# A change to a kernel

A Trainium2 kernel in raw Bass. Each change is traced through the code before it is run; then its result is given, and at the end why.

## The inputs

From the reference program:

~~~python
kernel_name = 'mk_hybrid_d1_jaxref_r8_c79df8'
~~~

The reference program's inputs, by name, type and shape:

~~~text
L0_attn_a_x: float32 [2, 1024, 128]
L0_attn_a_Wq: float32 [128, 128]
L0_attn_a_bq: float32 [128]
L0_attn_a_Wk: float32 [128, 128]
L0_attn_a_bk: float32 [128]
L0_attn_a_Wv: float32 [128, 128]
L0_attn_a_bv: float32 [128]
L0_attn_a_Wo: float32 [128, 128]
L0_attn_a_bo: float32 [128]
L0_attn_b_w_qkv: float32 [128, 384]
L0_attn_b_b_qkv: float32 [384]
L0_attn_b_w_out: float32 [128, 128]
L0_attn_b_b_out: float32 [128]
L0_ffn_expert_sel: float32 [64, 128]
L0_ffn_keys: float32 [64, 128, 128]
L0_ffn_values: float32 [64, 128, 128]
~~~

## The kernel

This version passes the check below. Parts that the changes do not touch are left out, as marked.

~~~python
from contextlib import ExitStack
import concourse.bass as bass
from concourse import mybir
P = 128
ALU = mybir.AluOpType
ACT = mybir.ActivationFunctionType
AX = mybir.AxisListType.X
F32 = mybir.dt.float32
BF16 = mybir.dt.bfloat16
I32 = mybir.dt.int32
U32 = mybir.dt.uint32
TOP = 4
HEADS = 16
DH = 8
NEG = -1e30
LN_EPS = 1e-5
K_SIG, K_TANH, K_RELU = 0.2, 0.15, 0.1
SAT = 17.5
def hybrid_kernel(nc, x_in, Wq, bq, Wk, bk, Wv, bv, Wo, bo, w_qkv, b_qkv, w_out, b_out,
                  expert_sel, keys, values, out):
    B, T, D = x_in.shape
    E, _, F = keys.shape
    NT = T // P
    assert D == P and F == P and NT == 8 and E == 64 and B == 2
    TILES = (T * TOP + E * (P - 1)) // P
    GT = 4
    RING = 4
    GROUPS = -(-TILES // (RING * GT)) * RING
    SLOTS = GROUPS * GT * P
    HG = 4
    UNITS = HEADS // HG
    W = 512
    PARTS = 3
    BIAS0 = PARTS * PARTS * DH
    SC_B = DH ** -0.5
    x_v = x_in.rearrange("b (t p) d -> b p t d", p=P)
    out_v = out.rearrange("b (t p) d -> b p t d", p=P)
    STORES = 3 * PARTS - 1
    LOADS = 2 * PARTS + 1
    ALL = B * UNITS
    xbuf = [nc.dram_tensor(f"expert_in{b}", [SLOTS, D], F32, kind="Internal").ap() for b in range(B)]
    ybuf = [nc.dram_tensor(f"expert_out{b}", [SLOTS, D], F32, kind="Internal").ap() for b in range(B)]
    qk_dram = nc.dram_tensor("qk_parts", [B, 2, HEADS, 2 * PARTS - 1, DH, T], BF16, kind="Internal").ap()
    ctx = ExitStack()
    with ctx:
        def sb(name, shape, dt=F32):
            return ctx.enter_context(nc.sbuf_tensor(name, shape, dt))
        sems = {}
        def sem(name):
            if name not in sems:
                sems[name] = ctx.enter_context(nc.semaphore(name))
            return sems[name]
# ... lines 53 to 59 left out
        before = sb("before", [P, P], BF16)
# ... lines 61 to 94 left out
        tile_expert = sb("tile_expert", [1, B, P], I32)
        pos = sb("pos", [P, NT, E])
        prod = sb("prod", [P, 2, NT, E])
        mask2 = prod[:, 0].rearrange("p t e -> p (t e)").bitcast(BF16).rearrange("p (t j e) -> p t j e", t=NT, j=2)
        slot_f = sb("slot_f", [P, TOP, NT])
        slot = sb("slot", [P, B, TOP, NT], I32)
        xg = [sb(f"xg{r}", [P, GT, D])[:] for r in range(2)] + [prod[:, r].rearrange("p t e -> p (t e)").rearrange("p (j d) -> p j d", j=GT) for r in range(2)]
        xgT = sb("xgT", [P, 2, GT * P])
        wk = sb("wk", [P, 2, GT, F])
        hT = sb("hT", [P, 2, GT * P])
        wraw = hT[:].rearrange("p r n -> p (r n)")[:, 0:5 * P].rearrange("p (i n) -> p i n", i=5)
        yt = [sb(f"yt{r}", [P, GT * D])[:] for r in range(2)]
        oh_f = onehot[:].rearrange("p t j e -> p (t j e)").bitcast(F32)
        yt += [oh_f[:, r * GT * D:(r + 1) * GT * D] for r in range(2)]
        yg = sb("yg", [P, TOP, NT, D])
        SCR = 15104
        scr = sb("attention", [P, SCR])
        at = [0]
        def part(n, dt=F32):
            k = n * (2 if dt == BF16 else 4) // 4
            v = scr[:, at[0]:at[0] + k]
            at[0] += k
            assert at[0] <= SCR, at[0]
            return v if dt == F32 else v.bitcast(dt)
# ... lines 119 to 121 left out
        th1 = part(2 * T).rearrange("p (r n) -> p r n", r=2)
        th2 = part(2 * T).rearrange("p (r n) -> p r n", r=2)
        pr = part(2 * T).rearrange("p (r n) -> p r n", r=2)
        pT = part(2 * T).rearrange("p (r n) -> p r n", r=2)
        mx, nb, rs, rr = part(NT), part(NT), part(NT), part(NT)
        at[0] = 0
        qst = part(2 * HG * T, BF16).rearrange("p (r h n) -> p r h n", r=2, h=HG)
        kst = part(2 * HG * T, BF16).rearrange("p (r h n) -> p r h n", r=2, h=HG)
        at_ring = at[0]
        pex = part(2 * HG * W).rearrange("p (r n) -> p r n", r=2)
        at_after = at[0]
        at[0] = at_ring
        qk_parts = [[part(T, BF16) for _ in range(PARTS)] for _ in range(2)]
        rest = part(T)
        assert at[0] <= at_after
        at[0] = at_after
        vaug_flat = part(B * NT * HEADS * (DH + 1)).rearrange("p (n c) -> p n c", c=DH + 1)
        vaug = vaug_flat.rearrange("p (b t h) c -> p b t h c", b=B, t=NT)
        att = yg[:, 0]
        av_sb = yg[:, 1, 0:W // D, :].rearrange("p t d -> p (t d)")
        mxp = part(2 * HG * NT).rearrange("p (c h t) -> p c h t", c=2, h=HG)
        mT = part(P)
        mparts = [part(P, BF16) for _ in range(PARTS)]
        rec = part(NT * HG).rearrange("p (t h) -> p t h", h=HG)
        zrow = part(P, BF16)
        q32, k32 = hT[:].rearrange("p r n -> p (r n)"), xgT[:].rearrange("p r n -> p (r n)")
        attT = pex[:, 0, 0:T]
        ps = ctx.enter_context(nc.psum_tensor("ps", [P, 8, W], F32))
        def banks(a, n=1):
            return ps[:, a:a + n, :].rearrange("p b n -> p (b n)")
        block = ctx.enter_context(nc.Block())
        PHASES = [("a", 0, 0), ("r", 0, 0), ("a", 0, 1), ("r", 0, 1), ("f", 0, 0), ("f", 0, 1),
                  ("c", 0, 0), ("p", 1, 0), ("c", 0, 1), ("p", 1, 1), ("m", 1, 0),
                  ("u", 1, 0), ("r", 1, 0), ("u", 1, 1), ("r", 1, 1),
                  ("f", 1, 0), ("f", 1, 1), ("c", 1, 0), ("c", 1, 1)]
        def leave(name):
            return sem(f"{name}_left")
        def enter(eng, name, i):
            if i:
                for other in ("pe", "act", "dve"):
                    if other != name:
                        eng.wait_ge(sem(f"{other}_left"), i)
        def norm_no(i):
            return sum(kind in "apr" for kind, _, _ in PHASES[:i])
        def inst(L, b):
            return 2 * L + b
        STEPS = [(0, kt) for kt in range(4)] + [(1, 0)] + [(1, kt) for kt in range(4, 8)] + [(1, kt) for kt in range(1, 4)]
        NS = len(STEPS)
        LAST = [s for s in range(NS) if s + 1 == NS or STEPS[s + 1][0] != STEPS[s][0]]
        def step_cols(s):
            c, kt = STEPS[s]
            q0 = max(kt * P, c * W)
            return q0, (c + 1) * W - q0
        def in_bank(w):
            return min(HG, W // w)
        def chunks(s):
            k = min(HG, 2 * in_bank(step_cols(s)[1]))
            return [range(h, h + k) for h in range(0, HG, k)]
        def chunks_before(s):
            return sum(len(chunks(k)) for k in range(s))
        NCH = chunks_before(NS)
        PIECES = []
        for qt in range(NT):
            for c in range(qt * P // W + 1):
                w = min(W, (qt + 1) * P - c * W)
                PIECES += [(range(h, h + in_bank(w)), qt, c, w) for h in range(0, HG, in_bank(w))]
        NP = len(PIECES)
        FEED = range(1, 10)
        S_NEG = FEED[-1]
        def pieces_of(s):
            if s not in FEED:
                return range(0)
            cols = [step_cols(k)[1] for k in FEED]
            total = sum(len(hs) * w for hs, _, _, w in PIECES)
            at, acc = [0], 0
            for k in FEED:
                acc += step_cols(k)[1]
                n = at[-1]
                while n < NP and sum(len(hs) * w for hs, _, _, w in PIECES[:n + 1]) * sum(cols) <= acc * total:
                    n += 1
                at.append(n)
            at[-1] = NP
            return range(at[s - FEED[0]], at[s - FEED[0] + 1])
        @block.sync
        def _(sp):
# ... lines 207 to 228 left out
            def ffn(L, b):
# ... lines 230 to 234 left out
                def load(g, r):
                    sp.dma_start(xg[r], xr[bass.ds(g, 1)].rearrange("a p j d -> (a p) j d")).then_inc(sem(f"xg_loaded{r}"), 16)
                for r in range(RING):
                    if b:
# ... lines 239 to 244 left out
            def store_parts(b):
                for i in range(2):
                    for p in range(PARTS):
                        sp.wait_ge(sem("part_ready"), (b * 2 + i) * PARTS + p + 1)
                        for k in range(p, 2 * PARTS - 1 if i else PARTS, PARTS):
                            sp.dma_start(qk_dram[b, i, :, k], qk_parts[i][p]).then_inc(sem("parts_stored"), 16)
            def load_unit(U):
                b, u = divmod(U, UNITS)
                r = U % 2
                hs = slice(u * HG, (u + 1) * HG)
                if U >= 2:
                    sp.wait_ge(sem("scores_issued"), NCH * (U - 1))
                for k in range(PARTS):
                    rows = slice(k * PARTS * DH, (k + 1) * PARTS * DH)
                    sp.dma_start(qst[rows, r], qk_dram[b, 0, hs, 0:PARTS].rearrange("h p d n -> (p d) h n")).then_inc(sem(f"qk_loaded{r}"), 16)
                    sp.dma_start(kst[rows, r], qk_dram[b, 1, hs, k:k + PARTS].rearrange("h p d n -> (p d) h n")).then_inc(sem(f"qk_loaded{r}"), 16)
                sp.dma_start(qst[BIAS0:BIAS0 + PARTS, r].rearrange("p h (t q) -> p (h t) q", q=P),
                             zrow[0:PARTS, :].unsqueeze(1).to_broadcast([PARTS, HG * NT, P])).then_inc(sem(f"qk_loaded{r}"), 16)
            def maxima(U):
                r = U % 2
                sp.wait_ge(sem("max_parts"), U + 1)
                for p in range(PARTS):
                    sp.dma_start(qst[BIAS0 + p:BIAS0 + p + 1, r].rearrange("a h (t q) -> a (h t) q", q=P),
                                 mparts[p][0:HG * NT, :]).then_inc(sem(f"max_loaded{r}"), 16)
            for i, (kind, L, b) in enumerate(PHASES):
                if kind == "f":
                    ffn(L, b)
                if kind == "p":
                    store_parts(b)
                    sp.wait_ge(sem("parts_stored"), 16 * STORES * (b + 1))
                    if b == 0:
                        sp.wait_ge(sem("stacks_cleared"), 1)
                        load_unit(0)
                        load_unit(1)
                if kind == "m":
                    maxima(0)
                if kind == "u":
                    for U in range(b * UNITS, (b + 1) * UNITS):
                        if U + 1 < ALL:
                            maxima(U + 1)
                        if U + 2 < ALL:
                            load_unit(U + 2)
                if kind == "c" and L == 1:
                    sp.wait_ge(sem("combined"), inst(L, b) + 1)
                    sp.dma_start(out_v[b], x[:, b]).then_inc(sem("out_stored"), 16)
            sp.wait_ge(sem("out_stored"), 16 * B)
        @block.gpsimd
        def _(pool):
# ... lines 293 to 300 left out
            g.memset(mask_kq[:], 0.0).then_inc(made, 1)
            pool.wait_ge(made, 7)
            for m, op, fill, cm in ((ident, ALU.not_equal, 1.0, 1), (identb, ALU.not_equal, 1.0, 1),
                                    (before, ALU.is_gt, 0.0, -1), (upto, ALU.is_ge, 0.0, -1),
# ... lines 305 to 308 left out
            def scatter(L, b):
                pool.wait_ge(sem("slots_ready"), inst(L, b) + 1)
                if L == 0:
                    pool.wait_ge(sem("xbuf_zeroed"), 16 * B * (SLOTS * D // P // (TOP * NT * D)))
                for t in range(NT):
                    for j in range(TOP):
                        g.indirect_dma_start(xbuf[b], bass.IndirectOffsetOnAxis(ap=slot[:, b, j, t:t + 1], axis=0),
                                             xn[:, b, t, :], None).then_inc(sem(f"scattered{b}"), 16)
            def gather(L, b):
                n = inst(L, b)
                for r in range(RING):
                    pool.wait_ge(sem(f"y_stored{r}"), 16 * (GROUPS // RING) * (n + 1))
                if n:
                    pool.wait_ge(sem("combined"), n)
                for j in range(TOP):
                    for t in range(NT):
                        g.indirect_dma_start(yg[:, j, t, :], None, ybuf[b],
                                             bass.IndirectOffsetOnAxis(ap=slot[:, b, j, t:t + 1], axis=0)).then_inc(sem(f"gathered{j}"), 16)
            for kind, L, b in PHASES:
                if kind == "r":
                    scatter(L, b)
                if kind == "f":
                    gather(L, b)
        @block.scalar
        def _(act):
            a = nc.scalar
            def norm(n):
                act.wait_ge(sem("xnT_ps"), 2 * n + 1)
                a.copy(xnT[:, 0:W], banks(4)).then_inc(sem("xnT_ready"), 1)
            def attn_a(b):
                act.wait_ge(sem("a_proj_ps"), 3 * b + 1)
                a.activation(qT, banks(0, 2), ACT.Identity, bias=bcol[:, 0:1]).then_inc(sem("a_proj"), 1)
                act.wait_ge(sem("a_proj_ps"), 3 * b + 3)
                a.activation(vT, banks(4, 2), ACT.Identity, bias=bcol[:, 2:3]).then_inc(sem("a_vT"), 1)
                def tanhs(i):
                    n, r = b * NT + i, i % 2
                    act.wait_ge(sem("a_scores"), n + 1)
                    if i >= 2:
                        act.wait_ge(sem("a_theta"), n - 1)
                    a.activation(th1[:, r], banks(2 * r, 2), ACT.Tanh).then_inc(sem("tanh_ready"), 1)
                    a.activation(th2[:, r], banks(2 * r, 2), ACT.Tanh, scale=0.5).then_inc(sem("tanh_ready"), 1)
                def probs(i):
                    n, r = b * NT + i, i % 2
                    act.wait_ge(sem("a_theta"), n + 1)
                    if i >= 2:
                        act.wait_ge(sem("a_pT_ps"), 2 * (n - 1))
                    a.activation(pr[:, r], th2[:, r], ACT.Exp, scale=K_RELU, bias=nb[:, i:i + 1],
                                 accum_out=rs[:, i:i + 1]).then_inc(sem("a_probs"), 1)
                def pT_evac(i):
                    n, r = b * NT + i, i % 2
                    if i >= 2:
                        act.wait_ge(sem("a_out_ps"), n - 1)
                    for c in range(2):
                        act.wait_ge(sem("a_pT_ps"), 2 * n + c + 1)
                        a.copy(pT[:, r, c * W:(c + 1) * W], banks(4 + c)).then_inc(sem("a_pT"), 1)
                tanhs(0)
                tanhs(1)
                probs(0)
                pT_evac(0)
                for i in range(NT - 1):
                    probs(i + 1)
                    if i + 2 < NT:
                        tanhs(i + 2)
                    pT_evac(i + 1)
            def route(L, b):
                n = inst(L, b)
                act.wait_ge(sem("top_ready"), n + 1)
                a.activation(eg[:], top[:, :, 0:TOP], ACT.Exp, scale=-1.0).then_inc(sem("gate_exp"), 1)
            def ffn(L, b):
                G0 = inst(L, b) * GROUPS
                def xT(g, r, late):
                    act.wait_ge(sem("xgT_ps"), G0 + g + 1)
                    if late:
                        act.wait_ge(sem("h_ps"), G0 + g - 1)
                    a.copy(xgT[:, r], banks(r)).then_inc(sem("xgT_ready"), 1)
                yv = ybuf[b].rearrange("(g j p) d -> g p j d", j=GT, p=P)
                def y(g, r, k):
                    act.wait_ge(sem("y_ps"), G0 + g + 1)
                    if k is not None:
                        act.wait_ge(sem(f"y_stored{r}"), 16 * (inst(L, b) * (GROUPS // RING) + k))
                    a.copy(yt[r], banks(4 + r % 2)).then_inc(sem("y_ready"), 1)
                def store(g, r):
                    act.wait_ge(sem("y_ready"), G0 + g + 1)
                    act.dma_start(yv[bass.ds(g, 1)].rearrange("a p j d -> (a p) j d"),
                                  yt[r].rearrange("p (j d) -> p j d", j=GT)).then_inc(sem(f"y_stored{r}"), 16)
                first = 0 if inst(L, b) else None
                for g in range(RING + 2):
# ... lines 396 to 409 left out
            def project_b(b):
                act.wait_ge(sem("b_proj_ps"), 3 * b + 1)
                a.activation(q32, banks(0, 2), ACT.Identity, bias=bcol[:, 3:4]).then_inc(sem("b_q32"), 1)
                act.wait_ge(sem("b_proj_ps"), 3 * b + 2)
                a.activation(k32, banks(2, 2), ACT.Identity, bias=bcol[:, 4:5]).then_inc(sem("b_k32"), 1)
            def units(b):
                for U in range(b * UNITS, (b + 1) * UNITS):
                    for s in range(NS):
                        w = step_cols(s)[1]
                        if U == 0 and s == 0:
                            act.wait_ge(sem("parts_stored"), 16 * STORES * B)
                        if U * NS + s >= 2:
                            act.wait_ge(sem("pv_done"), U * NS + s - 1)
                        for j, hs in enumerate(chunks(s)):
                            n = U * NCH + chunks_before(s) + j
                            act.wait_ge(sem("scores_issued"), n + 1)
                            k = min(len(hs), in_bank(w))
                            nb_ = len(hs) // k
                            a.activation(pex[:, s % 2, hs[0] * w:(hs[0] + len(hs)) * w].rearrange("p (b n) -> p b n", b=nb_),
                                         ps[:, 2 * (n % 2):2 * (n % 2) + nb_, 0:k * w], ACT.Exp, scale=SC_B).then_inc(sem("b_exp"), 1)
                act.wait_ge(sem("attT_ps"), b + 1)
                a.copy(attT, banks(0, 2)).then_inc(sem("attT"), 1)
            for i, (kind, L, b) in enumerate(PHASES):
# ... lines 433 to 439 left out
        def _(dve):
            v = nc.vector
            chain = [0]
            def link(ins):
                chain[0] += 1
                ins.then_inc(sem("dve_chain"), 1)
                dve.wait_ge(sem("dve_chain"), chain[0])
# ... lines 447 to 489 left out
                def finish(i):
                    n = b * NT + i
                    dve.wait_ge(sem("a_probs"), n + 1)
                    link(v.reciprocal(rr[:, i:i + 1], rs[:, i:i + 1]))
                    dve.wait_ge(sem("a_out_ps"), n + 1)
                    v.scalar_tensor_tensor(x[:, b, i, :], banks(6 + i % 2)[:, 0:D], rr[:, i:i + 1], xb[:, i, :],
                                           ALU.mult, ALU.add).then_inc(sem("a_done"), 1)
# ... lines 497 to 503 left out
            def route(L, b):
                n = inst(L, b)
                dve.wait_ge(sem("logits_ps"), n + 1)
                link(v.tensor_scalar(lg[:], banks(6).rearrange("p (t e) -> p t e", e=E), SAT, None, ALU.min))
                for t in range(NT):
                    ins = v.max(top[:, t, :], lg[:, t, :])
                link(ins)
                dve.sem_inc(sem("top_ready"), 1)
                for t in range(NT):
                    ins = v.max_index(topi[:, t, :], top[:, t, :], lg[:, t, :])
                link(ins)
                link(v.tensor_copy(topf[:], topi[:, :, 0:TOP]))
                for t in range(NT):
                    ins = v.tensor_tensor(onehot[:, t], iota_f[:, 0:E].unsqueeze(1).to_broadcast([P, TOP, E]),
                                          topf[:, t, :].unsqueeze(2).to_broadcast([P, TOP, E]), ALU.is_equal)
                link(ins)
                link(v.tensor_tensor(mask2, onehot[:, :, 0:2, :], onehot[:, :, 2:4, :], ALU.add))
                v.tensor_tensor(mask[:], mask2[:, :, 0], mask2[:, :, 1], ALU.add).then_inc(sem("mask_ready"), 1)
                dve.wait_ge(sem("gate_exp"), n + 1)
                link(v.tensor_scalar(eg1[:], eg[:], 1.0, None, ALU.add))
                v.reciprocal(gates[:, b], eg1[:])
                dve.wait_ge(sem("count_ps"), n + 1)
                link(v.tensor_scalar(cnt_i[:], ps[0:E, 0, 0:1], float(P - 1), None, ALU.add))
                link(v.tensor_scalar(tls_i[:], cnt_i[:], 7, None, ALU.arith_shift_right))
                link(v.tensor_copy(tls[:], tls_i[:]))
                v.tensor_copy(tlsB[:], tls[:].to_broadcast([E, P])).then_inc(sem("tiles_ready"), 1)
                dve.wait_ge(sem("base_ps"), n + 1)
                v.tensor_copy(endt[:], ps[0:E, 1, 0:1])
                link(v.tensor_scalar(base[:], ps[:, 2, 0:E], float(P), None, ALU.mult))
                v.tensor_scalar(cmp[:], iota_f[0:E, :], endt[:], None, ALU.is_ge).then_inc(sem("ended_ready"), 1)
                link(v.tensor_tensor(pos[:], banks(7).rearrange("p (t e) -> p t e", e=E),
                                     base[:].unsqueeze(1).to_broadcast([P, NT, E]), ALU.add))
                for j in range(TOP):
                    link(v.tensor_tensor(prod[:, j % 2], onehot[:, :, j, :], pos[:], ALU.mult))
                    ins = v.tensor_reduce(slot_f[:, j, :], prod[:, j % 2], AX, ALU.add)
                link(ins)
                v.tensor_copy(slot[:, b], slot_f[:]).then_inc(sem("slots_ready"), 1)
                dve.wait_ge(sem("expert_ps"), n + 1)
                v.tensor_scalar(tile_expert[:, b, :], ps[0:1, 3, 0:P], float(E - 1), None, ALU.min).then_inc(sem("tile_experts"), 1)
                if b == B - 1:
                    dve.wait_ge(sem("tile_experts"), n + 1)
                    dve.sem_inc(sem("routings_left"), 1)
            def ffn(L, b):
# ... lines 547 to 557 left out
                def relu(g, r, late):
                    dve.wait_ge(sem("h_ps"), G0 + g + 1)
                    if late:
                        dve.wait_ge(sem("y_ps"), G0 + g - 1)
                    v.tensor_scalar(hT[:, r], banks(2 + r), 0.0, None, ALU.max).then_inc(sem("hT_ready"), 1)
                weights(0, 0, False)
                weights(1, 1, False)
# ... lines 565 to 583 left out
                        v.scalar_tensor_tensor(x[:, b, t, :], yg[:, j, t, :], gates[:, b, t, j:j + 1], x[:, b, t, :],
                                               ALU.mult, ALU.add).then_inc(sem("combine_step"), 1)
                dve.wait_ge(sem("combine_step"), NT * TOP * (n + 1))
                dve.sem_inc(sem("combined"), 1)
            def project_b(b):
                if b == 0:
                    for r in range(2):
                        v.memset(qst[:, r], 0.0)
                        v.memset(kst[:, r], 0.0)
                    v.memset(zrow, 0.0)
                    link(v.memset(vaug_flat[:, :, DH:DH + 1], 1.0))
                    for r in range(2):
                        ins = v.memset(kst[64:96, r], 1.0)
                    link(ins)
                    dve.sem_inc(sem("stacks_cleared"), 1)
                v.tensor_tensor(x[:, b], x[:, b], brow[:, 2:3, :].to_broadcast([P, NT, D]), ALU.add)
                if b:
                    dve.wait_ge(sem("parts_stored"), 16 * STORES * b)
                for i, (name, full) in enumerate((("b_q32", q32), ("b_k32", k32))):
                    dve.wait_ge(sem(name), b + 1)
                    hi, mid, lo = qk_parts[i]
                    for k, (dst, src) in enumerate(((hi, full), (mid, rest))):
                        link(v.tensor_copy(dst, src))
                        dve.sem_inc(sem("part_ready"), 1)
                        if k == 0:
                            link(v.tensor_tensor(rest, full, hi, ALU.subtract))
                    v.tensor_tensor(lo, rest, mid, ALU.subtract).then_inc(sem("part_ready"), 1)
                    dve.wait_ge(sem("part_ready"), (b * 2 + i + 1) * PARTS)
                dve.wait_ge(sem("b_proj_ps"), 3 * b + 3)
                v.tensor_tensor(vaug[:, b, :, :, 0:DH],
                                banks(6, 2).rearrange("p (t h d) -> p t h d", t=NT, h=HEADS),
                                brow[:, 1, :].rearrange("p (h d) -> p h d", d=DH).unsqueeze(1).to_broadcast([P, NT, HEADS, DH]),
                                ALU.add)
            def piece(U, k):
                hs, qt, c, w = PIECES[k]
                n = U * NP + k
                dve.wait_ge(sem("max_ps"), n + 1)
                v.reduce_max(mxp[:, c, hs[0]:hs[0] + len(hs), qt:qt + 1].rearrange("p h a -> p (h a)"),
                             banks(5 + n % 2)[:, 0:len(hs) * w].rearrange("p (h n) -> p h n", n=w), AX).then_inc(sem("max_read"), 1)
            def negate(U):
                dve.wait_ge(sem("max_read"), (U + 1) * NP)
                h2 = W // P
                link(v.tensor_tensor(mxp[:, 0, :, h2:], mxp[:, 0, :, h2:], mxp[:, 1, :, h2:], ALU.max))
                link(v.tensor_scalar(mxp[:, 0], mxp[:, 0], -1.0, None, ALU.mult))
                dve.sem_inc(sem("max_ready"), 1)
            def max_split(U):
                dve.wait_ge(sem("maxT_ps"), U + 1)
                if U:
                    dve.wait_ge(sem(f"max_loaded{(U - 1) % 2}"), 16 * PARTS * ((U - 1) // 2 + 1))
                m = HG * NT
                src = ps[0:m, 7, 0:P]
                link(v.tensor_copy(mparts[0][0:m], src))
                link(v.tensor_tensor(mT[0:m], src, mparts[0][0:m], ALU.subtract))
                link(v.tensor_copy(mparts[1][0:m], mT[0:m]))
                link(v.tensor_tensor(mparts[2][0:m], mT[0:m], mparts[1][0:m], ALU.subtract))
                dve.sem_inc(sem("max_parts"), 1)
            def first_maxima():
                for k in range(NP):
                    piece(0, k)
                negate(0)
                max_split(0)
            def units(b):
                for t in range(UNITS * NS + 4):
                    u, s = divmod(t, NS)
                    U = b * UNITS + u
# ... lines 649 to 655 left out
                    if 0 <= e < UNITS * NS and e % NS in LAST:
                        n = (b * UNITS + e // NS) * len(LAST) + LAST.index(e % NS)
                        dve.wait_ge(sem("pv_done"), b * UNITS * NS + e + 1)
                        if n:
                            dve.wait_ge(sem("avT_ps"), n)
                        v.tensor_copy(av_sb, banks(4)).then_inc(sem("av_ready"), 1)
                    e = t - 3
                    if 0 <= e < UNITS * NS and e % NS in LAST:
                        c = LAST.index(e % NS)
                        eu = e // NS
                        n = (b * UNITS + eu) * len(LAST) + c
                        dve.wait_ge(sem("avT_ps"), n + 1)
                        q = W // P
                        src = banks(7).rearrange("p (t h c) -> p t h c", t=q, h=HG)
                        link(v.reciprocal(rec[:, 0:q, :], src[:, :, :, DH]))
                        dst = att[:, c * q:(c + 1) * q, eu * HG * DH:(eu + 1) * HG * DH].rearrange("p t (h d) -> p t h d", d=DH)
                        v.tensor_tensor(dst, src[:, :, :, 0:DH], rec[:, 0:q, :].unsqueeze(3).to_broadcast([P, q, HG, DH]),
# ... lines 673 to 685 left out
        def _(pe):
            def mm(o, lhsT, rhs, start=True, stop=True, **kw):
                return nc.tensor.matmul(o, lhsT, rhs, start=start, stop=stop, **kw)
            pe.wait_ge(sem("const_made"), 14)
# ... lines 690 to 694 left out
            def norm(n, b):
                for t in range(NT):
                    pe.wait_ge(sem("xn_ready"), n * NT + t + 1)
                    ins = nc.tensor.transpose(banks(4, 2)[:, t * P:(t + 1) * P], xn[:, b, t, :], ident[:])
                    if t % 4 == 3:
                        ins.then_inc(sem("xnT_ps"), 1)
                pe.wait_ge(sem("xnT_ready"), 2 * (n + 1))
            def project(o, w):
                for c in range(T // W):
                    ins = mm(banks(o + c), w, xnT[:, c * W:(c + 1) * W])
                return ins
            def attn_a(b):
# ... lines 707 to 711 left out
                ins.then_inc(sem("a_vp_ps"), 1)
                def scores(i):
                    n = b * NT + i
                    if i == 0:
                        pe.wait_ge(sem("a_proj"), 2 * (b + 1))
                    if i >= 2:
                        pe.wait_ge(sem("tanh_ready"), 2 * (n - 1))
                        pe.wait_ge(sem("a_relu"), n - 1)
                    for c in range(2):
                        ins = mm(banks(2 * (i % 2) + c), qT[:, i * P:(i + 1) * P], kT[:, c * W:(c + 1) * W])
                    ins.then_inc(sem("a_scores"), 1)
                def transposes(i):
                    n = b * NT + i
                    pe.wait_ge(sem("a_probs"), n + 1)
                    if i:
                        pe.wait_ge(sem("a_pT"), 2 * n)
                    for k in range(NT):
                        ins = nc.tensor.transpose(banks(4, 2)[:, k * P:(k + 1) * P], pr[:, i % 2, k * P:(k + 1) * P], ident[:])
                        if k % 4 == 3:
                            ins.then_inc(sem("a_pT_ps"), 1)
                def product(i):
                    n = b * NT + i
                    pe.wait_ge(sem("a_pT"), 2 * (n + 1))
                    if i == 0:
                        pe.wait_ge(sem("a_vp"), b + 1)
                    if i >= 2:
                        pe.wait_ge(sem("a_done"), n - 1)
                    for k in range(NT):
                        ins = mm(banks(6 + i % 2)[:, 0:D], pT[:, i % 2, k * P:(k + 1) * P], vp[:, k, :], k == 0, k == NT - 1)
                    ins.then_inc(sem("a_out_ps"), 1)
                scores(0)
                scores(1)
                transposes(0)
                for i in range(NT):
                    if i + 2 < NT:
                        scores(i + 2)
                    product(i)
                    if i + 1 < NT:
                        transposes(i + 1)
            def route(L, b):
                n = inst(L, b)
                for t in range(NT):
                    ins = mm(banks(6)[:, t * E:(t + 1) * E], xnT[:, t * P:(t + 1) * P], wT[:, 4, 0:E])
                ins.then_inc(sem("logits_ps"), 1)
                pe.wait_ge(sem("mask_ready"), n + 1)
                for t in range(NT):
                    ins = mm(ps[0:E, 0, 0:1], mask[:, t, :], onesb[:, 0:1], t == 0, t == NT - 1)
                ins.then_inc(sem("count_ps"), 1)
                for t in range(NT):
                    o = banks(7)[:, t * E:(t + 1) * E]
                    mm(o, before[:], mask[:, t, :], True, t == 0)
                    for k in range(t):
                        mm(o, onesb[:], mask[:, k, :], False, k == t - 1)
                pe.wait_ge(sem("tiles_ready"), n + 1)
                mm(ps[0:E, 1, 0:1], upto[0:E, 0:E], tls[:])
                mm(ps[:, 2, 0:E], tlsB[:], before[0:E, 0:E]).then_inc(sem("base_ps"), 1)
                pe.wait_ge(sem("ended_ready"), n + 1)
                mm(ps[0:1, 3, 0:P], onesb[0:E, 0:1], cmp[:]).then_inc(sem("expert_ps"), 1)
            def ffn(L, b):
                m = inst(L, b)
# ... lines 772 to 816 left out
            def project_b(b):
                project(0, wqkv[:, 0:D]).then_inc(sem("b_proj_ps"), 1)
                project(2, wqkv[:, D:2 * D]).then_inc(sem("b_proj_ps"), 1)
                for t in range(NT):
                    ins = mm(banks(6, 2)[:, t * D:(t + 1) * D], xnT[:, t * P:(t + 1) * P], wqkv[:, 2 * D:3 * D])
                ins.then_inc(sem("b_proj_ps"), 1)
            def piece(U, k):
                hs, qt, c, w = PIECES[k]
                n = U * NP + k
                if k == 0:
                    pe.wait_ge(sem(f"qk_loaded{U % 2}"), 16 * LOADS * (U // 2 + 1))
                if n >= 2:
                    pe.wait_ge(sem("max_read"), n - 1)
                diag = c == qt * P // W
                for i, h in enumerate(hs):
                    o = banks(5 + n % 2)[:, i * w:(i + 1) * w]
                    ins = mm(o, qst[:, U % 2, h, qt * P:(qt + 1) * P], kst[:, U % 2, h, c * W:c * W + w], True, not diag)
                    if diag:
                        ins = mm(o[:, w - P:w], identb[:], mask_qk[:], False, True)
                ins.then_inc(sem("max_ps"), 1)
            bank7 = {"maxT": 0, "avT": 0}
            def bank7_free():
                if bank7["maxT"]:
                    pe.wait_ge(sem("max_parts"), bank7["maxT"])
                if bank7["avT"]:
                    pe.wait_ge(sem("att_ready"), bank7["avT"])
            def maxT(U):
                pe.wait_ge(sem("max_ready"), U + 1)
                bank7_free()
                nc.tensor.transpose(ps[0:HG * NT, 7, 0:P], mxp[:, 0].rearrange("p h t -> p (h t)"), ident[:]).then_inc(sem("maxT_ps"), 1)
                bank7["maxT"] += 1
            def first_maxima():
                for k in range(NP):
                    piece(0, k)
                maxT(0)
            def score(U, s, j, hs):
                n = U * NCH + chunks_before(s) + j
                if s == 0 and j == 0:
                    pe.wait_ge(sem(f"max_loaded{U % 2}"), 16 * PARTS * (U // 2 + 1))
                if n >= 2:
                    pe.wait_ge(sem("b_exp"), n - 1)
                c, kt = STEPS[s]
                q0, w = step_cols(s)
                diag = kt * P >= c * W
                for i, h in enumerate(hs):
                    k = i % in_bank(w)
                    o = banks(2 * (n % 2) + i // in_bank(w))[:, k * w:(k + 1) * w]
                    ins = mm(o, kst[:, U % 2, h, kt * P:(kt + 1) * P], qst[:, U % 2, h, q0:q0 + w], True, not diag)
                    if diag:
                        ins = mm(o[:, 0:P], identb[:], mask_kq[:], False, True)
                ins.then_inc(sem("scores_issued"), 1)
            def weigh(U, s):
                b, u = divmod(U, UNITS)
                c, kt = STEPS[s]
                q0, w = step_cols(s)
                pe.wait_ge(sem("b_exp"), U * NCH + chunks_before(s + 1))
                if kt == 0:
                    k = U * len(LAST) + c
                    if k:
                        pe.wait_ge(sem("av_ready"), k)
                for h in range(HG):
                    ins = mm(ps[32 * h:32 * h + DH + 1, 4, q0 - c * W:q0 - c * W + w], vaug[:, b, kt, u * HG + h, :],
                             pex[:, s % 2, h * w:(h + 1) * w], kt == 0, s in LAST, tile_position=(0, 32 * h), skip_group_check=True)
                ins.then_inc(sem("pv_done"), 1)
            def units(b):
                for t in range(UNITS * NS + 4):
                    u, s = divmod(t, NS)
                    U = b * UNITS + u
                    feeds = u < UNITS and U + 1 < ALL
                    ks = pieces_of(s) if feeds else range(0)
                    if u < UNITS:
                        groups = chunks(s)
                        for j, hs in enumerate(groups):
                            score(U, s, j, hs)
                            for k in ks[j * len(ks) // len(groups):(j + 1) * len(ks) // len(groups)]:
                                piece(U + 1, k)
                    if 1 <= t <= UNITS * NS:
                        weigh(b * UNITS + (t - 1) // NS, (t - 1) % NS)
                    e = t - 3
                    if 0 <= e < UNITS * NS and e % NS in LAST:
                        pe.wait_ge(sem("av_ready"), (b * UNITS + e // NS) * len(LAST) + LAST.index(e % NS) + 1)
                        bank7_free()
                        for k in range(W // P):
                            ins = nc.tensor.transpose(banks(7)[:, k * P:(k + 1) * P], av_sb[:, k * P:(k + 1) * P], ident[:])
                        ins.then_inc(sem("avT_ps"), 1)
                        bank7["avT"] += 1
                    if feeds and s == S_NEG + 1:
                        maxT(U + 1)
                pe.wait_ge(sem("att_ready"), (b + 1) * UNITS * len(LAST))
                for t in range(NT):
                    ins = nc.tensor.transpose(banks(0, 2)[:, t * P:(t + 1) * P], att[:, t, :], ident[:])
# ... lines 908 to 919 left out
_INS = ['L0_attn_a_x', 'L0_attn_a_Wq', 'L0_attn_a_bq', 'L0_attn_a_Wk', 'L0_attn_a_bk', 'L0_attn_a_Wv', 'L0_attn_a_bv',
        'L0_attn_a_Wo', 'L0_attn_a_bo', 'L0_attn_b_w_qkv', 'L0_attn_b_b_qkv', 'L0_attn_b_w_out', 'L0_attn_b_b_out',
        'L0_ffn_expert_sel', 'L0_ffn_keys', 'L0_ffn_values']
def kernel(**inputs):
# ... lines 924 to 929 left out
    for name in _INS:
        a = _np.ascontiguousarray(inputs[name])
        arrays[f"in_{name}"] = a
        args.append(nc.dram_tensor(f"in_{name}", a.shape, _mybir.dt.from_np(a.dtype), kind="ExternalInput").ap())
    o = nc.dram_tensor("out_x", inputs['L0_attn_a_x'].shape, _mybir.dt.float32, kind="ExternalOutput").ap()
# ... lines 935 to 938 left out
~~~

## The check

Each version is built for the chip and then run in the instruction-level simulator with its race detector on. The run must end, and the outputs must be finite and agree with the reference within bounds. A version can fail by a data race, a semaphore race, a deadlock, NaN or inf, wrong values, a read of memory that it has not written, or a refusal by the build. The simulator fills memory that was never written with NaN and refuses most reads of bytes that still belong to an earlier tile.

## Change 1, to the kernel above

~~~diff
--- before.py
+++ after.py
@@ -98,12 +98,14 @@
         mask2 = prod[:, 0].rearrange("p t e -> p (t e)").bitcast(BF16).rearrange("p (t j e) -> p t j e", t=NT, j=2)
         slot_f = sb("slot_f", [P, TOP, NT])
         slot = sb("slot", [P, B, TOP, NT], I32)
-        xg = [sb(f"xg{r}", [P, GT, D])[:] for r in range(2)] + [prod[:, r].rearrange("p t e -> p (t e)").rearrange("p (j d) -> p j d", j=GT) for r in range(2)]
-        xgT = sb("xgT", [P, 2, GT * P])
-        wk = sb("wk", [P, 2, GT, F])
+        exp_a = sb("expert_bufs_a", [P, 4, GT * D])
+        exp_b = sb("expert_bufs_b", [P, 4, GT * D])
+        xg = [exp_a[:, r].rearrange("p (j d) -> p j d", d=D) for r in range(2)] + [prod[:, r].rearrange("p t e -> p (t e)").rearrange("p (j d) -> p j d", j=GT) for r in range(2)]
+        xgT = exp_b[:, 0:2]
+        wk = exp_b[:, 2:4].rearrange("p r (j f) -> p r j f", f=F)
         hT = sb("hT", [P, 2, GT * P])
         wraw = hT[:].rearrange("p r n -> p (r n)")[:, 0:5 * P].rearrange("p (i n) -> p i n", i=5)
-        yt = [sb(f"yt{r}", [P, GT * D])[:] for r in range(2)]
+        yt = [exp_a[:, 2 + r] for r in range(2)]
         oh_f = onehot[:].rearrange("p t j e -> p (t j e)").bitcast(F32)
         yt += [oh_f[:, r * GT * D:(r + 1) * GT * D] for r in range(2)]
         yg = sb("yg", [P, TOP, NT, D])
@@ -125,8 +127,12 @@
         pT = part(2 * T).rearrange("p (r n) -> p r n", r=2)
         mx, nb, rs, rr = part(NT), part(NT), part(NT), part(NT)
         at[0] = 0
-        qst = part(2 * HG * T, BF16).rearrange("p (r h n) -> p r h n", r=2, h=HG)
-        kst = part(2 * HG * T, BF16).rearrange("p (r h n) -> p r h n", r=2, h=HG)
+        qst2 = part(2 * HG * T, BF16).rearrange("p (r h n) -> p r h n", r=2, h=HG)
+        kst2 = part(2 * HG * T, BF16).rearrange("p (r h n) -> p r h n", r=2, h=HG)
+        stack3 = [e[:].rearrange("p r n -> p (r n)").bitcast(BF16).rearrange("p (h n) -> p h n", h=HG) for e in (exp_a, exp_b)]
+        QRING = 3
+        qst = [qst2[:, 0], qst2[:, 1], stack3[0]]
+        kst = [kst2[:, 0], kst2[:, 1], stack3[1]]
         at_ring = at[0]
         pex = part(2 * HG * W).rearrange("p (r n) -> p r n", r=2)
         at_after = at[0]
@@ -144,14 +150,14 @@
         mparts = [part(P, BF16) for _ in range(PARTS)]
         rec = part(NT * HG).rearrange("p (t h) -> p t h", h=HG)
         zrow = part(P, BF16)
-        q32, k32 = hT[:].rearrange("p r n -> p (r n)"), xgT[:].rearrange("p r n -> p (r n)")
+        q32, k32 = hT[:].rearrange("p r n -> p (r n)"), xgT.rearrange("p r n -> p (r n)")
         attT = pex[:, 0, 0:T]
         ps = ctx.enter_context(nc.psum_tensor("ps", [P, 8, W], F32))
         def banks(a, n=1):
             return ps[:, a:a + n, :].rearrange("p b n -> p (b n)")
         block = ctx.enter_context(nc.Block())
         PHASES = [("a", 0, 0), ("r", 0, 0), ("a", 0, 1), ("r", 0, 1), ("f", 0, 0), ("f", 0, 1),
-                  ("c", 0, 0), ("p", 1, 0), ("c", 0, 1), ("p", 1, 1), ("m", 1, 0),
+                  ("c", 0, 0), ("p", 1, 0), ("m", 1, 0), ("c", 0, 1), ("p", 1, 1),
                   ("u", 1, 0), ("r", 1, 0), ("u", 1, 1), ("r", 1, 1),
                   ("f", 1, 0), ("f", 1, 1), ("c", 1, 0), ("c", 1, 1)]
         def leave(name):
@@ -165,7 +171,7 @@
             return sum(kind in "apr" for kind, _, _ in PHASES[:i])
         def inst(L, b):
             return 2 * L + b
-        STEPS = [(0, kt) for kt in range(4)] + [(1, 0)] + [(1, kt) for kt in range(4, 8)] + [(1, kt) for kt in range(1, 4)]
+        STEPS = [(1, kt) for kt in range(8)] + [(0, kt) for kt in range(4)]
         NS = len(STEPS)
         LAST = [s for s in range(NS) if s + 1 == NS or STEPS[s + 1][0] != STEPS[s][0]]
         def step_cols(s):
@@ -186,7 +192,7 @@
                 w = min(W, (qt + 1) * P - c * W)
                 PIECES += [(range(h, h + in_bank(w)), qt, c, w) for h in range(0, HG, in_bank(w))]
         NP = len(PIECES)
-        FEED = range(1, 10)
+        FEED = range(0, 9)
         S_NEG = FEED[-1]
         def pieces_of(s):
             if s not in FEED:
@@ -250,21 +256,21 @@
                             sp.dma_start(qk_dram[b, i, :, k], qk_parts[i][p]).then_inc(sem("parts_stored"), 16)
             def load_unit(U):
                 b, u = divmod(U, UNITS)
-                r = U % 2
+                r = U % QRING
                 hs = slice(u * HG, (u + 1) * HG)
-                if U >= 2:
-                    sp.wait_ge(sem("scores_issued"), NCH * (U - 1))
+                if U >= QRING:
+                    sp.wait_ge(sem("scores_issued"), NCH * (U - QRING + 1))
                 for k in range(PARTS):
                     rows = slice(k * PARTS * DH, (k + 1) * PARTS * DH)
-                    sp.dma_start(qst[rows, r], qk_dram[b, 0, hs, 0:PARTS].rearrange("h p d n -> (p d) h n")).then_inc(sem(f"qk_loaded{r}"), 16)
-                    sp.dma_start(kst[rows, r], qk_dram[b, 1, hs, k:k + PARTS].rearrange("h p d n -> (p d) h n")).then_inc(sem(f"qk_loaded{r}"), 16)
-                sp.dma_start(qst[BIAS0:BIAS0 + PARTS, r].rearrange("p h (t q) -> p (h t) q", q=P),
+                    sp.dma_start(qst[r][rows], qk_dram[b, 0, hs, 0:PARTS].rearrange("h p d n -> (p d) h n")).then_inc(sem(f"qk_loaded{r}"), 16)
+                    sp.dma_start(kst[r][rows], qk_dram[b, 1, hs, k:k + PARTS].rearrange("h p d n -> (p d) h n")).then_inc(sem(f"qk_loaded{r}"), 16)
+                sp.dma_start(qst[r][BIAS0:BIAS0 + PARTS].rearrange("p h (t q) -> p (h t) q", q=P),
                              zrow[0:PARTS, :].unsqueeze(1).to_broadcast([PARTS, HG * NT, P])).then_inc(sem(f"qk_loaded{r}"), 16)
             def maxima(U):
-                r = U % 2
+                r = U % QRING
                 sp.wait_ge(sem("max_parts"), U + 1)
                 for p in range(PARTS):
-                    sp.dma_start(qst[BIAS0 + p:BIAS0 + p + 1, r].rearrange("a h (t q) -> a (h t) q", q=P),
+                    sp.dma_start(qst[r][BIAS0 + p:BIAS0 + p + 1].rearrange("a h (t q) -> a (h t) q", q=P),
                                  mparts[p][0:HG * NT, :]).then_inc(sem(f"max_loaded{r}"), 16)
             for i, (kind, L, b) in enumerate(PHASES):
                 if kind == "f":
@@ -273,17 +279,19 @@
                     store_parts(b)
                     sp.wait_ge(sem("parts_stored"), 16 * STORES * (b + 1))
                     if b == 0:
-                        sp.wait_ge(sem("stacks_cleared"), 1)
+                        sp.wait_ge(sem("stacks_cleared"), 3)
                         load_unit(0)
                         load_unit(1)
                 if kind == "m":
                     maxima(0)
                 if kind == "u":
+                    if b == 0:
+                        sp.wait_ge(sem("stack3_cleared"), 2)
                     for U in range(b * UNITS, (b + 1) * UNITS):
+                        if U + 2 < ALL:
+                            load_unit(U + 2)
                         if U + 1 < ALL:
                             maxima(U + 1)
-                        if U + 2 < ALL:
-                            load_unit(U + 2)
                 if kind == "c" and L == 1:
                     sp.wait_ge(sem("combined"), inst(L, b) + 1)
                     sp.dma_start(out_v[b], x[:, b]).then_inc(sem("out_stored"), 16)
@@ -324,7 +332,28 @@
                     for t in range(NT):
                         g.indirect_dma_start(yg[:, j, t, :], None, ybuf[b],
                                              bass.IndirectOffsetOnAxis(ap=slot[:, b, j, t:t + 1], axis=0)).then_inc(sem(f"gathered{j}"), 16)
-            for kind, L, b in PHASES:
+            def all_left(i):
+                for other in ("pe", "act", "dve"):
+                    pool.wait_ge(sem(f"{other}_left"), i)
+            for i, (kind, L, b) in enumerate(PHASES):
+                if (kind, L, b) == ("f", 0, 0):
+                    all_left(i)
+                    g.memset(zrow, 0.0).then_inc(sem("stack_zeroed"), 1)
+                    g.memset(qst2.rearrange("p r h n -> p (r h n)").bitcast(F32), 0.0).then_inc(sem("stacks_cleared"), 1)
+                    g.memset(kst2.rearrange("p r h n -> p (r h n)").bitcast(F32), 0.0).then_inc(sem("stack_zeroed"), 1)
+                    g.memset(vaug_flat[:, :, DH:DH + 1], 1.0).then_inc(sem("stacks_cleared"), 1)
+                    pool.wait_ge(sem("stack_zeroed"), 2)
+                    pool.wait_ge(sem("stacks_cleared"), 2)
+                    g.memset(kst2[64:96].rearrange("p r h n -> p (r h n)"), 1.0).then_inc(sem("stacks_cleared"), 1)
+                    pool.wait_ge(sem("stacks_cleared"), 3)
+                if kind == "u" and b == 0:
+                    all_left(i)
+                    g.memset(exp_a[:], 0.0).then_inc(sem("stack3_cleared"), 1)
+                    g.memset(exp_b[:], 0.0).then_inc(sem("stack_zeroed"), 1)
+                    pool.wait_ge(sem("stack_zeroed"), 3)
+                    pool.wait_ge(sem("stack3_cleared"), 1)
+                    g.memset(stack3[1][64:96], 1.0).then_inc(sem("stack3_cleared"), 1)
+                    pool.wait_ge(sem("stack3_cleared"), 2)
                 if kind == "r":
                     scatter(L, b)
                 if kind == "f":
@@ -346,6 +375,8 @@
                     if i >= 2:
                         act.wait_ge(sem("a_theta"), n - 1)
                     a.activation(th1[:, r], banks(2 * r, 2), ACT.Tanh).then_inc(sem("tanh_ready"), 1)
+                    if i >= 2:
+                        act.wait_ge(sem("a_probs"), n - 1)
                     a.activation(th2[:, r], banks(2 * r, 2), ACT.Tanh, scale=0.5).then_inc(sem("tanh_ready"), 1)
                 def probs(i):
                     n, r = b * NT + i, i % 2
@@ -363,13 +394,11 @@
                         a.copy(pT[:, r, c * W:(c + 1) * W], banks(4 + c)).then_inc(sem("a_pT"), 1)
                 tanhs(0)
                 tanhs(1)
-                probs(0)
-                pT_evac(0)
-                for i in range(NT - 1):
-                    probs(i + 1)
+                for i in range(NT):
+                    probs(i)
                     if i + 2 < NT:
                         tanhs(i + 2)
-                    pT_evac(i + 1)
+                    pT_evac(i)
             def route(L, b):
                 n = inst(L, b)
                 act.wait_ge(sem("top_ready"), n + 1)
@@ -587,15 +616,7 @@
                 dve.sem_inc(sem("combined"), 1)
             def project_b(b):
                 if b == 0:
-                    for r in range(2):
-                        v.memset(qst[:, r], 0.0)
-                        v.memset(kst[:, r], 0.0)
-                    v.memset(zrow, 0.0)
-                    link(v.memset(vaug_flat[:, :, DH:DH + 1], 1.0))
-                    for r in range(2):
-                        ins = v.memset(kst[64:96, r], 1.0)
-                    link(ins)
-                    dve.sem_inc(sem("stacks_cleared"), 1)
+                    dve.wait_ge(sem("stacks_cleared"), 3)
                 v.tensor_tensor(x[:, b], x[:, b], brow[:, 2:3, :].to_broadcast([P, NT, D]), ALU.add)
                 if b:
                     dve.wait_ge(sem("parts_stored"), 16 * STORES * b)
@@ -629,7 +650,7 @@
             def max_split(U):
                 dve.wait_ge(sem("maxT_ps"), U + 1)
                 if U:
-                    dve.wait_ge(sem(f"max_loaded{(U - 1) % 2}"), 16 * PARTS * ((U - 1) // 2 + 1))
+                    dve.wait_ge(sem(f"max_loaded{(U - 1) % QRING}"), 16 * PARTS * ((U - 1) // QRING + 1))
                 m = HG * NT
                 src = ps[0:m, 7, 0:P]
                 link(v.tensor_copy(mparts[0][0:m], src))
@@ -741,10 +762,11 @@
                     ins.then_inc(sem("a_out_ps"), 1)
                 scores(0)
                 scores(1)
+                scores(2)
                 transposes(0)
                 for i in range(NT):
-                    if i + 2 < NT:
-                        scores(i + 2)
+                    if i + 3 < NT:
+                        scores(i + 3)
                     product(i)
                     if i + 1 < NT:
                         transposes(i + 1)
@@ -824,13 +846,13 @@
                 hs, qt, c, w = PIECES[k]
                 n = U * NP + k
                 if k == 0:
-                    pe.wait_ge(sem(f"qk_loaded{U % 2}"), 16 * LOADS * (U // 2 + 1))
+                    pe.wait_ge(sem(f"qk_loaded{U % QRING}"), 16 * LOADS * (U // QRING + 1))
                 if n >= 2:
                     pe.wait_ge(sem("max_read"), n - 1)
                 diag = c == qt * P // W
                 for i, h in enumerate(hs):
                     o = banks(5 + n % 2)[:, i * w:(i + 1) * w]
-                    ins = mm(o, qst[:, U % 2, h, qt * P:(qt + 1) * P], kst[:, U % 2, h, c * W:c * W + w], True, not diag)
+                    ins = mm(o, qst[U % QRING][:, h, qt * P:(qt + 1) * P], kst[U % QRING][:, h, c * W:c * W + w], True, not diag)
                     if diag:
                         ins = mm(o[:, w - P:w], identb[:], mask_qk[:], False, True)
                 ins.then_inc(sem("max_ps"), 1)
@@ -852,7 +874,7 @@
             def score(U, s, j, hs):
                 n = U * NCH + chunks_before(s) + j
                 if s == 0 and j == 0:
-                    pe.wait_ge(sem(f"max_loaded{U % 2}"), 16 * PARTS * (U // 2 + 1))
+                    pe.wait_ge(sem(f"max_loaded{U % QRING}"), 16 * PARTS * (U // QRING + 1))
                 if n >= 2:
                     pe.wait_ge(sem("b_exp"), n - 1)
                 c, kt = STEPS[s]
@@ -861,7 +883,7 @@
                 for i, h in enumerate(hs):
                     k = i % in_bank(w)
                     o = banks(2 * (n % 2) + i // in_bank(w))[:, k * w:(k + 1) * w]
-                    ins = mm(o, kst[:, U % 2, h, kt * P:(kt + 1) * P], qst[:, U % 2, h, q0:q0 + w], True, not diag)
+                    ins = mm(o, kst[U % QRING][:, h, kt * P:(kt + 1) * P], qst[U % QRING][:, h, q0:q0 + w], True, not diag)
                     if diag:
                         ins = mm(o[:, 0:P], identb[:], mask_kq[:], False, True)
                 ins.then_inc(sem("scores_issued"), 1)
@@ -884,14 +906,15 @@
                     U = b * UNITS + u
                     feeds = u < UNITS and U + 1 < ALL
                     ks = pieces_of(s) if feeds else range(0)
-                    if u < UNITS:
-                        groups = chunks(s)
-                        for j, hs in enumerate(groups):
-                            score(U, s, j, hs)
-                            for k in ks[j * len(ks) // len(groups):(j + 1) * len(ks) // len(groups)]:
-                                piece(U + 1, k)
-                    if 1 <= t <= UNITS * NS:
-                        weigh(b * UNITS + (t - 1) // NS, (t - 1) % NS)
+                    groups = chunks(s) if u < UNITS else []
+                    parts = len(groups) + 1
+                    for j in range(parts):
+                        if j < len(groups):
+                            score(U, s, j, groups[j])
+                        elif 1 <= t <= UNITS * NS:
+                            weigh(b * UNITS + (t - 1) // NS, (t - 1) % NS)
+                        for k in ks[j * len(ks) // parts:(j + 1) * len(ks) // parts]:
+                            piece(U + 1, k)
                     e = t - 3
                     if 0 <= e < UNITS * NS and e % NS in LAST:
                         pe.wait_ge(sem("av_ready"), (b * UNITS + e // NS) * len(LAST) + LAST.index(e % NS) + 1)
~~~

### Trace

1. The diff, hunk by hunk.
- Buffers: `xg[0:2]` and `yt[0:2]` become views of `exp_a`; `xgT` and `wk` become views of `exp_b`.
- Stacks: `qst`/`kst` become three-entry lists, the third over `exp_a`/`exp_b`; `k32` follows `xgT`.
- `PHASES`: `("m",1,0)` moves ahead of `("c",0,1)` and `("p",1,1)`.
- `STEPS`: column block 1 first (kt 0 to 7), then block 0 (kt 0 to 3); `FEED` becomes 0 to 8.
- SP: `load_unit`/`maxima` use modulo 3, wait on `stacks_cleared` 3 and `stack3_cleared` 2, and load before maxima.
- Pool: clears at phases f(0,0) and u(1,0), after `all_left`.
- ACT attn_a: an added `a_probs` wait; `tanhs(i+2)` precedes `pT_evac(i)`.
- DVE: clears removed from `project_b`; `max_split` uses QRING.
- PE: `scores` run one tile further ahead; ring indices modulo 3; `weigh` is interleaved with pieces in `units`.

2. Space and views. The removed tensors were xg 2×512, xgT 1024, wk 2×512 and yt 2×512 floats, 4096 in all; exp_a and exp_b are 2048 each, so growth is zero. `stack3[i]` is 2048 fp32 words, 4096 bf16, split as h=4 by n=1024, which matches HG×T. Pool memsets address SBUF only, and `kst2[64:96]` starts on a 32-partition boundary. Nothing here is refused on the printed evidence.

3. Are the stacks written before use, given that the DVE memsets went? Pool at f(0,0), i=4, waits for three `_left` semaphores at 4, then clears `zrow`, `qst2`, `kst2` and the vaug ones column. It waits `stack_zeroed` 2 and `stacks_cleared` 2, then writes the ones in rows 64 to 95. The Trainium skill's GPSIMD page says consecutive Pool instructions are no barrier between cores; the two waits supply the order. SP and DVE both wait `stacks_cleared` 3, which needs all three increments. That closes it.

4. Third stack against other users of exp_a/exp_b. Pool at u(1,0), now index 11, waits `_left` 11, so p(1,1) with its `k32` is finished; the y stores were awaited by `gather`. SP waits `stack3_cleared` 2 before `load_unit(2)`. For the later xg loads into exp_a: SP first passes `maxima(7)`, behind `max_parts` 8, which follows PE work of unit 6, after every read by unit 5. TensorE matmuls complete in program order, so the old reads are over.

5. Ring counts. `load_unit(3)` waits `scores_issued` NCH×1, that is unit 0 finished, and writes slot 0. `load_unit(4)` waits NCH×2 for slot 1; `load_unit(7)` waits NCH×5 for slot 1, last used by unit 4. `qk_loaded0` is awaited at 112 for unit 0 and 224 for unit 3; the second group cannot start until PE is past the first wait. `max_loaded` at 48 and 96 agrees with `U // QRING + 1`. SP loading before maxima: at U=1 it waits for unit 0's scores, which need only maxima(0), already issued. No cycle arises from the ring itself.

6. Moved "m". PE runs `first_maxima` after `load_unit(0)`, which SP issues at the end of p(1,0); SP then waits `max_parts` 1. The DVE and PE orders agree. The phase dispatch lines are left out, so whether each phase calls `enter` is not decided here.

7. attn_a reorder. `scores(2)` needs `tanh_ready` 2 and `a_relu` 1; `scores(3)`, now before `product(0)`, needs `tanh_ready` 4 and `a_relu` 2. ACT issues `tanhs(0)` and `tanhs(1)` first, so 4 is reached. Whether DVE produces `a_relu` 2 before its `finish(0)` lies in left-out lines; no verdict rests on it. `tanhs(2)` waits `a_probs` 1 before overwriting `th2[0]`, whose reader `probs(0)` precedes it.

8. `STEPS` as a table. s=0 is (1,0), s=1 (1,1), ... s=7 (1,7), s=8 (0,0), ... s=11 (0,3). NS stays 12. LAST is now [7, 11], and index 0 of LAST belongs to c=1, index 1 to c=0. Before, LAST was [3, 11], with index 0 for c=0. Which code equates c with position in LAST? Two places in the units code: `weigh` and the DVE evacuation.

9. `weigh`, which no hunk touches:
`if kt == 0: k = U * len(LAST) + c; if k: pe.wait_ge(sem("av_ready"), k)`.
First trip, U=0, s=0: c=1, kt=0, so k = 0×2+1 = 1, and PE waits `av_ready` ≥ 1. In the passing code the first trip had c=0, k=0 and no wait. Second kt=0 trip, s=8: c=0, k=0, so no wait at all, the reverse of what bank 4 needs.

10. Can `av_ready` reach 1 beforehand? Its increment is `v.tensor_copy(av_sb, banks(4)).then_inc(sem("av_ready"), 1)`, reached for `e % NS in LAST`, first e=7, behind `dve.wait_ge(sem("pv_done"), b * UNITS * NS + e + 1)`, which is `pv_done` ≥ 8. `pv_done` is incremented only by the last matmul of each `weigh`, one per step. PE in `units(0)` at t=0 issues the scores of step 0; at t=1 it issues those of step 1, then calls `weigh(0, 0)`. That call stands at `av_ready` 1 with `pv_done` at 0. Seven further weighs plus this one are needed for 8, all behind this wait in PE's stream. DVE therefore waits for PE and PE for DVE.

11. Could another increment free it? The printed code has one `av_ready` increment, and PE's own transposition wait counts the first one as (0)×2+0+1 = 1, in agreement with that being the copy at e=7. Left-out DVE lines 649 to 655 sit between the start of the units loop body and this block; the count leaves no spare increment. The interleaving in `units` does not help, since `weigh` is called at t=1 in either form.

12. Second consequence: DVE takes `c = LAST.index(e % NS)` and writes `att[:, c * q:(c + 1) * q, ...]`, so block 1's results would go to tiles 0 to 3 and block 0's to 4 to 7. Those would be wrong values, but execution does not get that far.

13. Weighing. The ring, clears and aliasing in steps 3 to 5 close on waits. The reversed block order meets an unchanged wait whose count assumes c=0 first; it blocks PE on every schedule at the first `weigh` of unit 0. The swapped `att` tiles come later. The forecast is a hang.

Verdict before the run: it deadlocks (chance of passing: 2 in 100).

### Result

The version deadlocked.

~~~text
DeadlockException: Deadlock detected!
simulate(): machine quiescent with 52 timeline(s) still parked — deadlock:
  core 0 I-1808: parked on SemWait { wait: SyncWait { sync_type: semaphore, id: 163, ant_name: Some("pv_done"), wait_mode: sem_ge_imm, wait_value: Some(1), wait_reg: None }, receive_overhead_ns: 4 }
  core 0 I-249: parked on SemWait { wait: SyncWait { sync_type: semaphore, id: 118, ant_name: Some("max_parts"), wait_mode: sem_ge_imm, wait_value: Some(2), wait_reg: None }, receive_overhead_ns: 0 }
  core 0 I-4060: parked on SemWait { wait: SyncWait { sync_type: semaphore, id: 186, ant_name: Some("max_ps"), wait_mode: sem_ge_imm, wait_value: Some(47), wait_reg: None }, receive_overhead_ns: 7 }
[cut]
~~~

## Trying a fix

Steps 9 and 10 found it: `weigh(0, 0)` waits for `av_ready` 1. ACT's `pv_done` 1, SP's `max_parts` 2 and DVE's `max_ps` 47 (piece 8 of unit 1, placed after that weigh) follow; the message is cut. Step 12's tile slip is mended too.

~~~diff
--- before.py
+++ after.py
@@ -683,7 +683,7 @@
                     e = t - 3
                     if 0 <= e < UNITS * NS and e % NS in LAST:
-                        c = LAST.index(e % NS)
+                        c = STEPS[e % NS][0]
                         eu = e // NS
-                        n = (b * UNITS + eu) * len(LAST) + c
+                        n = (b * UNITS + eu) * len(LAST) + LAST.index(e % NS)
                         dve.wait_ge(sem("avT_ps"), n + 1)
                         q = W // P
@@ -894,5 +894,5 @@
                 pe.wait_ge(sem("b_exp"), U * NCH + chunks_before(s + 1))
                 if kt == 0:
-                    k = U * len(LAST) + c
+                    k = U * len(LAST) + sum(last < s for last in LAST)
                     if k:
                         pe.wait_ge(sem("av_ready"), k)
@@ -909,4 +909,5 @@
                     groups = chunks(s) if u < UNITS else []
                     parts = len(groups) + 1
+                    shares = max(1, len(groups)) if STEPS[(t - 1) % NS][1] == 0 else parts
                     for j in range(parts):
                         if j < len(groups):
@@ -914,5 +915,5 @@
                         elif 1 <= t <= UNITS * NS:
                             weigh(b * UNITS + (t - 1) // NS, (t - 1) % NS)
-                        for k in ks[j * len(ks) // parts:(j + 1) * len(ks) // parts]:
+                        for k in ks[j * len(ks) // shares:(j + 1) * len(ks) // shares]:
                             piece(U + 1, k)
                     e = t - 3
~~~

Steps 0 and 8 of unit 0 now wait for `av_ready` 0 and 1, and `att` tiles follow the real block. Likely DVE takes its pieces before the `av_sb` copy; at t=13 a piece behind `weigh` could then close a second cycle, so `shares` puts that step's pieces first. The left-out position of `max_split` beside the bank 7 transposition at t=10 remains the main risk. Chance of passing: 77 in 100.

The patched version passed the check.

The pass confirms that the first `weigh` no longer blocks and that values agree; the patched version was not run on a chip. At step 0 of unit 0 no wait is issued, rather than a wait for 0; later units wait there for twice their number. `shares` rests on a guess at left-out DVE lines, and no run tested it alone. It gives up the change's overlap of two pieces of step 1 after `weigh`. For unit 0 that is more order than needed, since `weigh(0, 0)` no longer waits for `av_ready`; for the later units it depends on the left-out DVE lines. Mending `k` alone would leave the `att` fault.

## Why change 1 failed

The rule comes from the code: a count of earlier events must follow the issue order. In the passing kernel block 0 came first, so c equalled the number of blocks already finished, for the `av_ready` count and for the tile index of `att` alike. The count of `LAST` entries below s restores the `av_ready` count, and with it bank 4's guard; the tile index needs the block number itself, which `STEPS[e % NS][0]` gives. A chip would hang too, since PE's stream waits on an increment that only its own later instructions allow.

The trace in hindsight. Step 9 decided it, with step 10 closing the cycle.

Step 5 is false in "which need only maxima(0)": before unit 0's later scores, PE also meets `piece(1, 0)`, which needs `qk_loaded1` at 112, and `maxT(1)`, which needs `max_ready` 2. `load_unit(1)` is issued earlier, so the wait itself stands.

Steps 6, 7 and 11 rested partly on left-out lines. The failing run reached unit 0's scores, so nothing in steps 6 and 7 hung first. Step 12's fault is real by the code, though no run showed its wrong values; the patched version removes it.

To carry over. When the order of a step list changes, check each semaphore count and output index derived from a block number or from a position in the list, and evaluate it at the first step and at each block change.
